# A change to a kernel

A Trainium2 kernel in raw Bass. Each change is traced through the code before it is run; then its result is given, and at the end why.

## The inputs

From the reference program:

~~~python
kernel_name = 'mk_decoder_postln_d1_seqx_r4_542f23'
~~~

The reference program's inputs, by name, type and shape:

~~~text
x: float32 [8, 512, 256]
ctx_1024: float32 [8, 512, 256]
L0_attn_Wqkv: float32 [256, 768]
L0_attn_Wout: float32 [256, 256]
L0_xattn_w_q: float32 [256, 256]
L0_xattn_b_q: float32 [256]
L0_xattn_w_k: float32 [256, 256]
L0_xattn_b_k: float32 [256]
L0_xattn_w_v: float32 [256, 256]
L0_xattn_b_v: float32 [256]
L0_xattn_w_o: float32 [256, 256]
L0_xattn_b_o: float32 [256]
L0_ffn_gate_w: float32 [8, 256]
L0_ffn_we_gate: float32 [8, 256, 256]
L0_ffn_we_up: float32 [8, 256, 256]
L0_ffn_we_down: float32 [8, 256, 256]
L0_ffn_ws_gate: float32 [512, 256]
L0_ffn_ws_up: float32 [512, 256]
L0_ffn_ws_down: float32 [256, 512]
~~~

## The kernel

This version passes the check below. Parts that the changes do not touch are left out, as marked.

~~~python
import concourse.bass as bass
from concourse import mybir
from contextlib import ExitStack
import numpy as np
F32 = mybir.dt.float32
F32R = mybir.dt.float32r
ALU = mybir.AluOpType
ACT = mybir.ActivationFunctionType
AX = mybir.AxisListType
P = 128
B, T, D = 8, 512, 256
H, HD = 16, 16
TT = T // P
FC = D // P
# ... lines 15 to 48 left out
ORDER = [task for half in (FIRST, SECOND) for s in sorted(TASKS[half]) for task in TASKS[half][s]
# ... lines 50 to 55 left out
    return b * PER[kind] + n + 1
def wait_alone(eng, s, value, met, least):
# ... lines 58 to 64 stand in the diff
        def sem(name):
            return ctx.enter_context(nc.semaphore(name))
        w = sb("w", [P, 2, FC, NW], F32R)
        ident = sb("ident", [P, P])
        trig = sb("trig", [P, 2, T])
        bcol = sb("bcol", [P, 3, FC])
        bo = sb("bo", [P, D])
        xin = sb("xin", [P, TT, D])
        raw = sb("raw", [P, FC, T])
        xf = sb("xf", [P, 2, FC, T], F32R)
        cf = sb("cf", [P, 2, FC, T], F32R)
        nf = cf
        ot = sb("ot", [P, NG, T])
        on = sb("on", [P, TT, D])
        res = sb("res", [P, TT, D])
        rot = res[:, :, :].rearrange("p (a u) d -> p a (u d)", a=2)
        cosq = sb("cosq", [P, 2, T])
# ... lines 82 to 90 left out
        st6 = sb("st6", [P, TT, 6])
# ... lines 92 to 94 left out
        eps = sb("eps", [P, TT, 1])
        zeros = sb("zeros", [P, ROW])
# ... lines 97 to 102 left out
        raw_w = [sem("raw_w0"), sem("raw_w1")]
        w_hi, w_ready, consts = sem("w_hi"), sem("w_ready"), sem("consts")
        consts_dma = sem("consts_dma")
        in_sem = {n: sem(f"{n}_in") for n in ("x", "c", "xin")}
        job_done = {k: sem(f"{k}_done") for k in PER if k not in ("x", "c")}
        read = {k: sem(f"{k}_read") for k in job_done}
        hi_done = {k: sem(f"{k}_hi") for k in SPLIT}
        lo_done = {k: sem(f"{k}_lo") if k in ("q", "k", "x", "c") else read[k] for k in SPLIT}
        sin_done = {k: sem(f"{k}_sin") for k in ("q", "k")}
        roped = {k: sem(f"{k}_roped") for k in ("q", "k")}
        self_out = [sem(f"self_out{m}") for m in range(FC)]
        ck_out, cq_out = sem("ck_out"), sem("cq_out")
        stack_in = [[sem(f"stack_in{a}{g}") for g in range(NG)] for a in range(2)]
        smax_done, max_done, st_done, exp_done, pv_done, oev_done = (
            [sem(f"{n}{a}") for a in range(2)] for n in ("smax", "max", "st", "exp", "pv", "oev"))
        mrow_in = [[sem(f"mrow_in{a}{g}") for g in range(2)] for a in range(2)]
        rden_done, stat_done, mv_done, var_done, rstd_done, ln_done = (
            [sem(f"{n}{a}") for a in range(2)] for n in ("rden", "stat", "mv", "var", "rstd", "ln"))
        x1b_done, x2_out, cleared = sem("x1b_done"), sem("x2_out"), sem("cleared")
# ... lines 122 to 160 left out
        def _(sp):
            for a in (SELF, CROSS):
                sp.dma_start(staged_w(a), w_att[:, :, columns(a)]).then_inc(raw_w[a], 16)
            sp.dma_start(trig[:, :, :], tables).then_inc(consts_dma, 16)
            sp.dma_start(bcol[:, :, :], b_cols).then_inc(consts_dma, 16)
            sp.dma_start(bo[:, :], bo_rows).then_inc(consts_dma, 16)
# ... lines 167 to 173 left out
            def stack(inst, before, g):
                a, b = inst
                m, rows = g // 2, slice(64 * (g % 2), 64 * (g % 2) + 64)
# ... lines 177 to 188 left out
                for r, (qp, kp) in enumerate(((HI, HI), (HI, LO), (LO, HI))):
                    for s, part in ((0, qp), (1, kp)):
                        if a == SELF:
                            src = hbm_self[m, rows, 2 * s + part, :]
                        else:
# ... lines 194 to 199 stand in the diff
                    wait_alone(sp, *ready, consts_dma, 48)
                sp.dma_start(dst, src[b, :, :, :]).then_inc(in_sem[name], 16)
            def half(h, k):
                cur, nxt, prv = instances(h, k)
                last = cur or prv
                if h == SECOND and isinstance(k, int) and k == -1:
                    sp.wait_ge(consts, 7)
# ... lines 207 to 210 left out
                if h == FIRST:
                    if exists(k + 1):
                        load("x", raw[:, :, :], xT, k + 1, (lo_done["c"], upto("c", k - 1, 0)) if exists(k - 1) else None)
                    if exists(k):
                        load("xin", xin[:, :, :], x, k, (read["w0"], upto("w0", k - 1, 1)) if exists(k - 1) else None)
                elif exists(k):
                    load("c", raw[:, :, :], cT, k, (lo_done["x"], upto("x", k + 1 if exists(k + 1) else k, 0)))
                for s in range(STEPS):
# ... lines 219 to 221 left out
                    if h == FIRST and s == 3 and exists(k - 1):
                        sp.wait_ge(lo_done["ck"], upto("ck", k - 1, 1))
                        sp.dma_start(hbm_ck, stage[:, :, 2:4, :].bitcast(F32)).then_inc(ck_out, 16)
                        sp.wait_ge(lo_done["cq"], upto("cq", k - 1, 1))
                        sp.dma_start(hbm_cq, stage[:, :, 0:2, :].bitcast(F32)).then_inc(cq_out, 16)
                    if h == SECOND and s in (3, 5) and exists(k + 1):
                        m = (s - 3) // 2
                        sp.wait_ge(lo_done["k"], upto("k", k + 1, m))
                        sp.dma_start(hbm_self[m], stage[:, m, :, :].bitcast(F32)).then_inc(self_out[m], 16)
# ... lines 231 to 236 stand in the diff
                    if nxt and s % TT == 0 and s:
# ... lines 238 to 244 stand in the diff
            pool.wait_ge(consts, 1)
            nc.gpsimd.affine_select(out=ident[:, :], in_=ident[:, :], compare_op=ALU.not_equal, fill=1.0,
                                    base=0, pattern=[[-1, P]], channel_multiplier=1).then_inc(consts, 1)
            nc.gpsimd.memset(mhalf[:, :, :], -0.5).then_inc(consts, 1)
            nc.gpsimd.memset(eps[:, :, :], EPS).then_inc(consts, 1)
            nc.gpsimd.memset(one[:, :], 1.0).then_inc(consts, 1)
            nc.gpsimd.memset(zeros[:, :], 0.0).then_inc(consts, 1)
            nc.gpsimd.memset(qk[0:96, 1, :, :].bitcast(F32), 0.0).then_inc(consts, 1)
            pool.wait_ge(consts, 7)
            pool.wait_ge(consts_dma, 48)
            def split_lo(kind, b, n, out, value, high):
                pool.wait_ge(hi_done[kind], upto(kind, b, n))
                nc.gpsimd.tensor_tensor(out, value, high.bitcast(F32), ALU.subtract).then_inc(lo_done[kind], 1)
            def half(h, k):
                for s in range(STEPS):
                    for kind, n, b in tasks(h, s, k):
# ... lines 261 to 275 left out
                        if kind in ("w0", "w1"):
                            a, at = int(kind[1]), slice(2 * n, 2 * n + 2)
# ... lines 278 to 291 left out
        def _(act):
            act.wait_ge(consts, 5)
# ... lines 294 to 365 left out
            def half(h, k):
# ... lines 367 to 370 left out
                for s in range(STEPS):
                    for kind, n, b in tasks(h, s - 1, k):
                        task(kind, n, b, cur, prv)
                    for j in range(HG):
                        if cur:
# ... lines 376 to 382 left out
                            nc.scalar.activation(prob[:, s % 2, j, :], ps_sc[:, (HG * s + j) % NSC, :],
                                                 ACT.Exp, scale=HD ** -0.5).then_inc(exp_done[a], 1)
# ... lines 385 to 390 left out
        def _(dve):
# ... lines 392 to 398 left out
            def split_lo(kind, b, n, out, high, bias=None, value=None):
                value = bank(kind, n) if value is None else value
                dve.wait_ge(hi_done[kind], upto(kind, b, n))
                if bias is None:
                    ins = nc.vector.tensor_tensor(out, value, high.bitcast(F32), ALU.subtract)
                else:
                    ins = nc.vector.scalar_tensor_tensor(out=out, in0=value, scalar=bias, in1=high.bitcast(F32),
                                                         op0=ALU.add, op1=ALU.subtract)
                ins.then_inc(read[kind], 1)
# ... lines 408 to 417 left out
            def task(kind, n, b):
# ... lines 419 to 458 left out
                if kind in ("w0", "w1"):
                    a, at = int(kind[1]), slice(2 * n, 2 * n + 2)
# ... lines 461 to 472 left out
                    nc.vector.tensor_tensor(res[:, at, :], bank(kind, n).rearrange("p (t n) -> p t n", t=2),
                                            (x1b if a else xin)[:, at, :], ALU.add).then_inc(read[kind], 1)
                    dve.wait_ge(read[kind], upto(kind, b, n))
                    for t in (2 * n, 2 * n + 1):
                        nc.vector.bn_stats(st6[:, t, :], res[:, t, :]).then_inc(stat_done[a], 1)
                    for t in (2 * n, 2 * n + 1):
                        wait_alone(dve, stat_done[a], b * TT + t + 1, w_hi, 1)
                        nc.vector.bn_aggr(mv[:, t, :], st6[:, t, :]).then_inc(mv_done[a], 1)
# ... lines 481 to 502 left out
        def _(pe):
            pe.wait_ge(w_ready, 2)
            pe.wait_ge(consts, 7)
# ... lines 506 to 513 left out
            def free_bank(kind, n, k):
                at = [t[:2] for t in ORDER].index((kind, n)) - 2
# ... lines 516 to 629 left out
NE = 8
# ... lines 631 to 633 left out
I = 256
IC = I // P
CAP = -(-5 * B * T * 2 // (4 * NE))
PLACES = NE * CAP
CH = 256
CT = CH // P
NCH = CAP // CH
CHUNKS = NE * NCH
CLEAR = PLACES // (B * P)
assert CAP % CH == 0 and NE % 2 == 0 and NCH >= 4
# ... lines 644 to 648 left out
TOKENS = B * T
ROW_W, ROW_N = D, D + NE
ROW = D + 2 * NE
PICKS = 3
KEPT = NCH
HELD = 3
EARLY = 2
# ... lines 656 to 661 stand in the diff
            return ctx.enter_context(nc.sbuf_tensor(name, shape, dt))
        def sem(name):
            return ctx.enter_context(nc.semaphore(name))
# ... lines 665 to 668 left out
        ident = sb("ident2", [P, P])
        before = sb("before", [P, P], BF16)
        ones = sb("ones", [P, P], BF16)
        idx = sb("idx", [P, 2, TT, NE])
# ... lines 673 to 682 stand in the diff
        hf = sb("hf", [P, 2, 2, IC, T], F32R)
        ym = sb("ym", [P, MARGIN, TT, D])
        st6 = sb("st62", [P, 2, TT, 6])
# ... lines 686 to 691 left out
        prod = sb("prod", [P, 2, TT, NE])
        place2 = sb("place2", [P, 2, TT])
# ... lines 694 to 700 stand in the diff
        ys = sb("ys", [P, NCH, CT, D])
        with nc.sbuf_tensor("we", [P, 3, 2, 3, FC, I], F32R) as shared_room:
            w0, w2, w3 = (shared_room[:, k, :, :, :, :] for k in range(3))
        weights = (w0, w1[:, :, :, :, :], w2, w3)
        sums_room = sb("totals", [P, 9, TT, D])
        def total(n):
            return sums_room[:, n, :, :]
        ps_gu = ctx.enter_context(nc.psum_tensor("ps_gu", [P, 4, T], F32))
        ps_dn = ctx.enter_context(nc.psum_tensor("ps_dn", [P, 2, T], F32))
        ps_t = ctx.enter_context(nc.psum_tensor("ps_t", [P, 2, T], F32))
        logits = ps_t[:, 1, 0:TT * NE].rearrange("p (t e) -> p t e", t=TT)
        counts = ps_t[:, 1, P:P + (TT + 1) * NE].rearrange("p (t e) -> p t e", e=NE)
        w_in = [sem("w_in0"), sem("w_in1")]
        wg_in, idx_in = sem("wg_in"), sem("idx_in")
        w_hi, w_lo, consts, ready = sem("we_hi"), sem("we_lo"), sem("consts2"), sem("ready")
        x_in = [sem(f"x2_in{q}") for q in range(HELD)]
        xt_done, xhi_done, xlo_done = sem("xt2_done"), sem("xhi_done"), sem("xlo_done")
        logits_done, shift_done, exp_done, step_done, cnt_done = (
            sem("logits_done"), sem("shift_done"), sem("rexp_done"), sem("step_done"), sem("cnt_done"))
        gu_done, silu_done, h_done, hhi_done, hlo_done = (
            sem("gu_done"), sem("silu_done"), sem("h_done"), sem("hhi_done"), sem("hlo_done"))
# ... lines 722 to 732 stand in the diff
            sem("both_done"), sem("total_done"), sem("moments_done"), sem("rstd2d"), sem("norm_done"))
        out_done = sem("out_done")
        TURNS, NJ = B * FC, len(JOBS)
        PER_BLOCK = 16 * 2 * TT
        block = ctx.enter_context(nc.Block())
        def after(eng, s, value):
            if not (isinstance(value, int) and value <= 0):
                eng.wait_ge(s, value)
        def by_pairs(eng, count, body, unit=1):
            def pair(k):
                for j in range(2 * unit):
                    body(k, j)
            pair(0)
            if count > 4 * unit:
                with eng.Fori(1, count // (2 * unit) - 1) as k:
                    pair(k)
            pair(count // (2 * unit) - 1)
        def chunk_of(kk, j):
            return 2 * NCH * kk + j
        def is_chunk(g):
            return not isinstance(g, int) or 0 <= g < CHUNKS
        def of_job(j, c):
# ... lines 755 to 760 stand in the diff
                return None
            n = e + 1 + NSHARED
            par = (j // NCH + 1) % 2
            return n, par, (kk + 1 if par else kk + 2) + 1
        even_rows = sums[0:TOKENS, :].rearrange("(i t p) d -> i p t d", t=TT, p=P)
        odd_rows = x2[0:TOKENS, :].rearrange("(i t p) d -> i p t d", t=TT, p=P)
        @block.sync
        def _(sp):
            def load_block(i):
                sp.dma_start(xin[:, i % HELD, :, 0:D], odd_rows[i]).then_inc(x_in[i % HELD], 16)
# ... lines 771 to 775 left out
            sp.dma_start(idx[:, :, :, :], index).then_inc(idx_in, 16)
            sp.dma_start(tok[:, :, :], numbers[:, 0:TT, :]).then_inc(idx_in, 16)
            sp.dma_start(spare[:, :, :, :].rearrange("p c t o -> p (c t) o"), numbers[:, TT:, :]).then_inc(idx_in, 16)
            load_block(1)
            load_weights(1, EXPERTS[1])
            load_block(2)
# ... lines 782 to 788 stand in the diff
                    load_block(i + HELD)
# ... lines 790 to 811 stand in the diff
                    load_weights((j // NCH + 3) % 2, e + 3)
            by_pairs(sp, CHUNKS, chunk, NCH)
            def load_even(n):
                sp.dma_start(total(n), even_rows[JOBS[B + n][0]]).then_inc(even_in[n // 3], 16)
            def load_odd(n):
# ... lines 817 to 823 stand in the diff
                sp.wait_ge(added[c], 16 * CT * NE)
            for n in range(HELD):
# ... lines 826 to 828 left out
            for n in range(B):
# ... lines 830 to 832 left out
                if n >= 2:
                    sp.wait_ge(norm_done, TT * (n - 1))
                    sp.dma_start(out[JOBS[B + n - 2][0], :, :, :], total(n - 2)).then_inc(out_done, 16)
            for n in range(B - 2, B):
                sp.wait_ge(norm_done, TT * (n + 1))
                sp.dma_start(out[JOBS[B + n][0], :, :, :], total(n)).then_inc(out_done, 16)
            sp.wait_ge(out_done, 16 * B)
        @block.gpsimd
        def _(pool):
            nc.gpsimd.memset(ident[:, :], 0.0).then_inc(consts, 1)
            nc.gpsimd.memset(before[:, :], 1.0).then_inc(consts, 1)
# ... lines 844 to 858 stand in the diff
                pool.wait_ge(step_done, (i + 1) * ROUTE_STEPS)
                for t in range(TT):
                    for c in range(2):
                        nc.gpsimd.indirect_dma_start(
                            rows_x, bass.IndirectOffsetOnAxis(ap=scat[:, q, c, t:t + 1], axis=0), xin[:, q, t, :],
                            None, bounds_check=PLACES - 1, oob_is_err=False).then_inc(scattered[q], 16)
            def add(kk, j):
# ... lines 866 to 874 stand in the diff
                        ys[:, c, t, :], None, bounds_check=TOKENS + CAP - 1, oob_is_err=True, compute_op=ALU.add) \
# ... lines 876 to 882 stand in the diff
                pool.wait_ge(odd_in[n % HELD], 16 * (n // HELD + 1))
                nc.gpsimd.tensor_tensor(total(n), total(n), xin[:, n % HELD, :, 0:D], ALU.add).then_inc(both_done, 1)
            for n in range(2):
                both(n)
            for n in range(B):
# ... lines 888 to 890 left out
                pool.wait_ge(moments_done, 2 * TT * (n + 1))
# ... lines 892 to 894 left out
                nc.gpsimd.tensor_tensor(rstd[:, q, :, :], mv[:, q, :, 1:2], eps[:, :, :], ALU.add).then_inc(rstd_done, 1)
# ... lines 896 to 902 left out
        def _(act):
            act.wait_ge(wg_in, 16)
            nc.scalar.activation(wg[:, HI, :, :], wgraw[:, :, :], ACT.Copy).then_inc(w_hi, 1)
            def split_hi(at, par, loaded):
                act.wait_ge(w_in[par], 16 * loaded)
                nc.scalar.activation(weights[at][:, HI, :, :, :].rearrange("p a f i -> p (a f i)"),
                                     wraw[:, par, :, :, :].rearrange("p a f i -> p (a f i)"),
                                     ACT.Copy).then_inc(w_hi, 1)
# ... lines 911 to 921 stand in the diff
                    act.wait_ge(h_done, of_job(j - 1, c))
                nc.scalar.activation(sg[:, c, :], ps_gu[:, 2 * c, :], ACT.Silu).then_inc(silu_done, 1)
            def h_hi(j, c):
# ... lines 925 to 947 stand in the diff
                gate(i, 0)
                if i + 1 < B:
                    x_hi(i + 1, 1)
                h_hi(i, 0)
# ... lines 952 to 958 stand in the diff
            for j in range(B, LATE):
# ... lines 960 to 962 left out
                keep(j - 1)
# ... lines 964 to 1001 stand in the diff
            by_pairs(act, CHUNKS, chunk, NCH)
            def norm(n):
                act.wait_ge(rstd_done, 4 * n + 4)
                for t in range(TT):
                    nc.scalar.activation(total(n)[:, t, :], total(n)[:, t, :], ACT.Identity, scale=rstd[:, n % 2, t, :],
                                         bias=shift[:, n % 2, t, :]).then_inc(norm_done, 1)
            weigh(CHUNKS - 2, 0, NCH - 2, NE - 1)
            for j in range(LATE, NJ):
                for c in range(IC):
                    gate(j, c)
# ... lines 1012 to 1023 stand in the diff
            nc.vector.memset(sel[:, TT, :], 0.0)
# ... lines 1025 to 1028 left out
            def split_lo(at, par, n):
                dve.wait_ge(w_hi, n + 2)
                nc.vector.tensor_tensor(weights[at][:, LO, :, :, :].rearrange("p a f i -> p (a f i)"),
                                        wraw[:, par, :, :, :].rearrange("p a f i -> p (a f i)"),
                                        weights[at][:, HI, :, :, :].rearrange("p a f i -> p (a f i)").bitcast(F32),
                                        ALU.subtract).then_inc(w_lo, 1)
            def x_lo(i, f):
                dve.wait_ge(xhi_done, i * FC + f + 1)
                nc.vector.tensor_tensor(xf[:, i, LO, f, :], ps_t[:, 0, :], xf[:, i, HI, f, :].bitcast(F32),
# ... lines 1038 to 1042 left out
            dve.wait_ge(idx_in, 48)
# ... lines 1044 to 1083 left out
            def place(i):
# ... lines 1085 to 1087 left out
                step(v.tensor_tensor(pos, counts[:, 0:TT, :], carry[:, :, :].to_broadcast([P, TT, NE]), ALU.add))
                v.tensor_tensor(carry[:, :, :], carry[:, :, :], counts[:, TT:TT + 1, :], ALU.add).then_inc(ready, 1)
                step(v.tensor_scalar(past, pos, float(CAP), float(PLACES), ALU.is_ge, ALU.mult))
                step(v.tensor_tensor(pos, pos, first_place, ALU.add))
                step(v.tensor_tensor(pos, pos, past, ALU.add))
                step(v.tensor_tensor(prod[:, :, :, :].rearrange("p c t e -> p c (t e)"),
                                     choice[:, :, :, :].rearrange("p c t e -> p c (t e)"),
                                     pos.rearrange("p t e -> p (t e)").unsqueeze(1).to_broadcast([P, 2, TT * NE]),
                                     ALU.mult))
                step(v.tensor_reduce(place2[:, :, :].rearrange("p c t -> p (c t)"),
                                     prod[:, :, :, :].rearrange("p c t e -> p (c t) e"), axis=AX.X, op=ALU.add))
# ... lines 1099 to 1101 left out
                step(v.tensor_copy(xin[:, q, :, ROW_W:ROW_W + NE], weight))
                step(v.tensor_copy(xin[:, q, :, ROW_N:ROW_N + 1], tok[:, :, :]))
                step(v.tensor_scalar(tok[:, :, :], tok[:, :, :], float(T), 0.0, ALU.add, ALU.add))
# ... lines 1105 to 1111 stand in the diff
                    dve.wait_ge(hlo_done, of_job(j - 1, c))
                nc.vector.tensor_tensor(h[:, c, :], ps_gu[:, 2 * c + 1, :], sg[:, c, :], ALU.mult).then_inc(h_done, 1)
            def h_lo(j, c):
                dve.wait_ge(hhi_done, of_job(j, c))
# ... lines 1116 to 1118 left out
            for i in range(B):
                if i + 1 < B:
                    x_lo(i + 1, 0)
                product(i, 0)
                if i + 1 < B:
# ... lines 1124 to 1148 stand in the diff
            def chunk_lo(g, p):
                dve.wait_ge(xhi_done, TURNS + g + 1)
                x_part = xf[:, B - 2 + p, :, :, 0:CH]
                nc.vector.tensor_tensor(x_part[:, LO, :, :], ps_t[:, p, :].rearrange("p (f t) -> p f t", f=FC),
                                        x_part[:, HI, :, :].bitcast(F32), ALU.subtract).then_inc(xlo_done, 1)
# ... lines 1154 to 1163 stand in the diff
                nc.vector.tensor_tensor(hf[:, p, LO, :, 0:CH], h[:, p, :].rearrange("p (c t) -> p c t", c=IC),
                                        hf[:, p, HI, :, 0:CH].bitcast(F32), ALU.subtract).then_inc(hlo_done, 1)
                nxt = split_next(kk, j)
# ... lines 1167 to 1183 stand in the diff
                    dve.wait_ge(moments_done, 2 * TT * n + TT + t)
                    nc.vector.bn_aggr(mv[:, q, t, :], st6[:, q, t, :]).then_inc(moments_done, 1)
            for j in range(LATE, NJ):
# ... lines 1187 to 1197 stand in the diff
                    for k, (a, b) in enumerate(parts):
                        ins = nc.tensor.matmul(o, l(a), r(b), start=(n == 0 and k == 0),
                                               stop=(n == len(pairs) - 1 and k == len(parts) - 1))
                return ins
            def turn(i, f):
                if f == 0:
                    pe.wait_ge(x_in[i % HELD], 16 * (i // HELD + 1))
                after(pe, xlo_done, i * FC + f)
                for t in range(TT):
                    ins = nc.tensor.transpose(ps_t[:, 0, P * t:P * t + P], xin[:, i % HELD, t, P * f:P * f + P],
                                              ident[:, :])
                ins.then_inc(xt_done, 1)
# ... lines 1210 to 1216 left out
            def gate_up(j, c):
                i, n = JOBS[j]
                for kind in range(2):
                    read = h_done if kind else silu_done
                    if j == LATE:
                        pe.wait_ge(read, of_chunk(CHUNKS - 2 + c))
                    elif j:
                        pe.wait_ge(read, of_job(j - 1, c))
                    products(ps_gu[:, 2 * c + kind, :],
                             [(lambda a, f=f: weights[n][:, a, kind, f, P * c:P * c + P], lambda b, f=f: xf[:, i, b, f, :])
                              for f in range(FC)]).then_inc(gu_done, 1)
            def down(j):
                i, n = JOBS[j]
# ... lines 1230 to 1238 stand in the diff
                                       [(lambda a, c=c: hf[:, j % 2, a, c, t:t + P], lambda b, c=c: weights[n][:, b, 2, c, :])
                                        for c in range(IC)])
                    ins.then_inc(dn_done, 1)
            def score(i):
                pe.wait_ge(xlo_done, i * FC + FC)
                after(pe, ready, i + 2)
# ... lines 1245 to 1253 left out
            for i in range(B):
# ... lines 1255 to 1261 left out
                    turn(i + 1, 1)
                gate_up(i, 1)
# ... lines 1264 to 1271 stand in the diff
                    pe.wait_ge(xlo_done, TURNS)
                    pe.wait_ge(ready, B + 2)
# ... lines 1274 to 1296 stand in the diff
                for kind in range(2):
                    pe.wait_ge(h_done if kind else silu_done, of_chunk(g - 2))
                    for c in range(IC):
# ... lines 1300 to 1306 stand in the diff
            for j in range(B, LATE):
# ... lines 1308 to 1314 stand in the diff
            chunk_down(CHUNKS - 1, (CHUNKS - 1) % 2, 3)
            gate_up(LATE, 1)
            for j in range(LATE + 1, NJ):
# ... lines 1318 to 1320 left out
            down(NJ - 1)
SCRATCH = {"x2": [TOKENS + CAP, D], "hbm_self": [FC, P, SLOTS, T], "hbm_ck": [P, FC, 2, T], "hbm_cq": [P, FC, 2, T],
# ... lines 1323 to 1329 stand in the diff
    f = {k: np.asarray(v) for k, v in inp.items()}
    def by_token(a):
        return np.ascontiguousarray(a.reshape(a.shape[0], TT, P, D).transpose(0, 2, 1, 3))
    def by_feature(a):
        return np.ascontiguousarray(a.transpose(0, 2, 1).reshape(a.shape[0], FC, P, T).transpose(0, 2, 1, 3))
    def col(b):
        return b.reshape(FC, P).transpose(1, 0)
    w_all = np.concatenate([f["L0_attn_Wqkv"], f["L0_attn_Wout"]]
                           + [f[f"L0_xattn_w_{n}"].T for n in ("q", "k", "v", "o")], axis=1)
    inv_freq = (1.0 / np.float32(10000.0) ** (np.arange(0, HD, 2, dtype=np.float32) / np.float32(HD))).astype(np.float32)
    angle = np.arange(T, dtype=np.float32)[None, :] * inv_freq[np.arange(P) % (HD // 2)][:, None]
    sign = np.where(np.arange(P) % 2 == 0, -1.0, 1.0).astype(np.float32)[:, None]
    def shared(a):
        return a.reshape(NSHARED, I, D)
    gate = np.concatenate([f["L0_ffn_we_gate"], shared(f["L0_ffn_ws_gate"])]).transpose(0, 2, 1)
    up = np.concatenate([f["L0_ffn_we_up"], shared(f["L0_ffn_ws_up"])]).transpose(0, 2, 1)
    down = np.concatenate([f["L0_ffn_we_down"].transpose(0, 2, 1), shared(f["L0_ffn_ws_down"].T)])
# ... lines 1347 to 1360 left out
def kernel(**inputs):
# ... lines 1362 to 1367 left out
    scratch = {n: nc.dram_tensor(n, s, F32, kind="Internal").ap() for n, s in SCRATCH.items()}
# ... lines 1369 to 1372 left out
~~~

## The check

Each version is built for the chip and then run in the instruction-level simulator with its race detector on. The run must end, and the outputs must be finite and agree with the reference within bounds. A version can fail by a data race, a semaphore race, a deadlock, NaN or inf, wrong values, a read of memory that it has not written, or a refusal by the build. The simulator fills memory that was never written with NaN and refuses most reads of bytes that still belong to an earlier tile.

## Change 1, to the kernel above

~~~diff
--- before.py
+++ after.py
@@ -58,7 +58,7 @@
     value = value if isinstance(value, int) else eng.snap(eng.to_reg(value))
     eng.wait_ge(met, least)
     eng.wait_ge(s, value)
-def attention_phase(nc, x, xT, cT, w_att, tables, b_cols, bo_rows, x2, hbm_self, hbm_ck, hbm_cq, slots_x):
+def attention_phase(nc, x, xT, cT, w_att, tables, b_cols, bo_rows, x2, hbm_self, hbm_ck, hbm_cq, slots_x, sums):
     with ExitStack() as ctx:
         def sb(name, shape, dt=F32):
             return ctx.enter_context(nc.sbuf_tensor(name, shape, dt))
@@ -194,6 +194,7 @@
                             src = (hbm_ck if s else hbm_cq)[rows, m, part, :]
                         sp.dma_start(qk[HD * r:HD * r + HD, s, HG * g:HG * g + HG, :].bitcast(F32),
                                      src.rearrange("(h d) t -> d h t", d=HD)).then_inc(stack_in[a][g], 16)
+            spare_rows = [rows[B * T:, :].rearrange("(k p a) d -> k p a d", k=B, p=SPARE_P) for rows in (sums, x2)]
             shares = slots_x.rearrange("g p t d -> (g p t) d").rearrange("(k p a) d -> k p a d", k=B, p=P)
             def load(name, dst, src, b, ready):
                 if ready is not None:
@@ -231,6 +232,9 @@
                     if h == FIRST and s == 10 and exists(k):
                         sp.dma_start(shares[k, :, :, :], zeros[:, :].unsqueeze(1).to_broadcast([P, CLEAR, ROW])) \
                             .then_inc(cleared, 16)
+                        for rows in spare_rows:
+                            sp.dma_start(rows[k, :, :, :], zeros[0:SPARE_P, 0:D].unsqueeze(1).to_broadcast([SPARE_P, SPARE_A, D])) \
+                                .then_inc(cleared, 16)
                     if h == FIRST and s == 13 and exists(k - 2):
                         wait_alone(sp, ln_done[CROSS], (k - 2) * TT + TT, consts_dma, 48)
                         sp.dma_start(x2_rows[k - 2, :, :, :], res[:, :, :]).then_inc(x2_out, 16)
@@ -238,7 +242,7 @@
                         stack(nxt, last, s // TT - 1)
             every_period(sp, half)
             sp.wait_ge(x2_out, B * 16)
-            sp.wait_ge(cleared, B * 16)
+            sp.wait_ge(cleared, 3 * B * 16)
         @block.gpsimd
         def _(pool):
             nc.gpsimd.memset(ident[:, :], 0.0).then_inc(consts, 1)
@@ -656,6 +660,8 @@
 JOBS = [(i, 0) for i in range(B)] + [(i, 1) for i in range(B - EARLY, B)] + [(i, 1) for i in range(B - EARLY)]
 LATE = B + EARLY
 MARGIN = 4
+SPARE_P = 32
+SPARE_A = CAP // (B * SPARE_P)
 def moe_phase(nc, x2, slots_x, sums, w_moe, w_gate, index, numbers, out):
     with ExitStack() as ctx:
         def sb(name, shape, dt=F32):
@@ -673,10 +679,10 @@
         mhalf = sb("mhalf2", [P, TT, 1])
         mone = sb("mone", [P, TT, 1])
         eps = sb("eps2", [P, TT, 1])
+        warm = sb("warm", [P, 2, B])
         xin = sb("x2in", [P, HELD, TT, ROW])
         tok = sb("tok", [P, TT, 1])
         spare = sb("spare", [P, NCH, CT, 1])
-        zrow = sb("zrow", [P, D])
         xf = sb("x2f", [P, B, 2, FC, T], F32R)
         sg = sb("sg", [P, 2, T])
         h = sb("h", [P, 2, T])
@@ -694,7 +700,7 @@
         scat = sb("scat", [P, HELD, 2, TT], U32)
         sel = sb("sel", [P, TT + 1, NE], BF16)
         carry = sb("carry", [P, 1, NE])
-        xs = sb("xs", [P, 2, CT, ROW])
+        xs = sb("xs", [P, NCH, CT, ROW])
         cw = sb("cw", [P, KEPT, CT, 1])
         extra = sb("extra", [P, CT, 1])
         dest = sb("dest", [P, KEPT, CT], U32)
@@ -722,11 +728,9 @@
         dn_done, ym_done = sem("dn_done"), sem("ym_done")
         sums_out = [sem("sums_out0"), sem("sums_out1")]
         scattered = [sem(f"scattered{q}") for q in range(HELD)]
-        xs_in = [sem("xs_in0"), sem("xs_in1")]
-        cgu_done = sem("cgu_done")
-        cdn_done, cy_done, picked = sem("cdn_done"), sem("cy_done"), sem("picked")
+        xs_in = [sem(f"xs_in{c}") for c in range(NCH)]
+        picked = sem("picked")
         added = [sem(f"added{c}") for c in range(NCH)]
-        spare_in = sem("spare_in")
         even_in = [sem(f"even_in{s}") for s in range(3)]
         odd_in = [sem(f"odd_in{n}") for n in range(HELD)]
         both_done, total_done, moments_done, rstd_done, norm_done = (
@@ -755,6 +759,14 @@
             return 2 * j + c + 1 + (CHUNKS if j >= LATE else 0)
         def of_chunk(g):
             return 2 * LATE + g + 1
+        def gu_of_job(j, k):
+            return 4 * j + k + 1 + (2 * CHUNKS if j >= LATE else 0)
+        def gu_of_chunk(g, k):
+            return 4 * LATE + 2 * g + k + 1
+        def out_of_job(j, pair):
+            return 2 * j + pair + 1 + (CT * CHUNKS if j >= LATE else 0)
+        def out_of_chunk(g, t):
+            return 2 * LATE + CT * g + t + 1
         def split_next(kk, j):
             e, c = 2 * kk + j // NCH, j % NCH
             if c != 2 or (isinstance(e, int) and not 1 <= e < NE - 1):
@@ -782,7 +794,7 @@
             sp.wait_ge(w_lo, 1)
             load_weights(2, EXPERTS[2])
             for i in range(B):
-                sp.wait_ge(ym_done, 2 * i + 2)
+                sp.wait_ge(ym_done, out_of_job(i, 1))
                 sp.dma_start(even_rows[i], ym[:, i % MARGIN, :, :]).then_inc(sums_out[i % 2], 16)
                 if i + HELD < B:
                     sp.wait_ge(scattered[i % HELD], PER_BLOCK * (i // HELD + 1))
@@ -790,22 +802,19 @@
                 if i < 3:
                     sp.wait_ge(w_lo, i + 2)
                     load_weights(i + 3, EXPERTS[i + 3])
-                if i == 4:
-                    for rows in (sums, x2):
-                        sp.dma_start(rows[TOKENS:, :].rearrange("(p a) d -> p a d", p=P),
-                                     zrow[:, :].unsqueeze(1).to_broadcast([P, CAP // P, D])).then_inc(spare_in, 16)
-            def load_chunk(g, p):
-                sp.dma_start(xs[:, p, :, :], slots_x[g]).then_inc(xs_in[p], 16)
+            def load_chunk(g, c):
+                sp.dma_start(xs[:, c, :, :], slots_x[g]).then_inc(xs_in[c], 16)
             for i in range(B - HELD, B):
                 sp.wait_ge(scattered[i % HELD], PER_BLOCK * (i // HELD + 1))
-            load_chunk(0, 0)
-            load_chunk(1, 1)
+            for g in range(NCH - 1):
+                load_chunk(g, g)
             def chunk(kk, j):
                 g = chunk_of(kk, j)
-                if is_chunk(g + 2):
-                    wait_alone(sp, picked, PICKS * (g + 1), idx_in, 48)
-                    wait_alone(sp, xt_done, TURNS + g + 1, idx_in, 48)
-                    load_chunk(g + 2, j % 2)
+                if is_chunk(g + NCH - 1):
+                    if is_chunk(g - 1):
+                        wait_alone(sp, picked, PICKS * g, idx_in, 48)
+                        wait_alone(sp, xt_done, TURNS + g, idx_in, 48)
+                    load_chunk(g + NCH - 1, (j - 1) % NCH)
                 e = 2 * kk + j // NCH
                 if j % NCH == 3 and (not isinstance(e, int) or 1 <= e < NE - 3):
                     wait_alone(sp, w_lo, e + 2 + NSHARED, idx_in, 48)
@@ -817,7 +826,7 @@
                 sp.dma_start(xin[:, n % HELD, :, 0:D], odd_rows[JOBS[B + n][0]]).then_inc(odd_in[n % HELD], 16)
             for c in range(NCH):
                 sp.wait_ge(added[c], 16 * CT * (NE - 1))
-            sp.wait_ge(cdn_done, CHUNKS - NCH)
+            sp.wait_ge(dn_done, of_chunk(CHUNKS - NCH - 1))
             for n in range(6):
                 load_even(n)
             for c in range(NCH):
@@ -844,15 +853,14 @@
             nc.gpsimd.memset(ones[:, :], 1.0).then_inc(consts, 1)
             nc.gpsimd.memset(mhalf[:, :, :], -0.5).then_inc(consts, 1)
             nc.gpsimd.memset(eps[:, :, :], EPS).then_inc(consts, 1)
-            nc.gpsimd.memset(zrow[:, :], 0.0).then_inc(consts, 1)
             nc.gpsimd.memset(xin[:, :, :, D:ROW], 0.0).then_inc(consts, 1)
             nc.gpsimd.memset(mone[:, :, :], -1.0).then_inc(consts, 1)
-            pool.wait_ge(consts, 8)
+            pool.wait_ge(consts, 7)
             nc.gpsimd.affine_select(out=ident[:, :], in_=ident[:, :], compare_op=ALU.not_equal, fill=1.0,
                                     base=0, pattern=[[-1, P]], channel_multiplier=1).then_inc(consts, 1)
             nc.gpsimd.affine_select(out=before[:, :], in_=before[:, :], compare_op=ALU.is_gt, fill=0.0,
                                     base=0, pattern=[[1, P]], channel_multiplier=-1).then_inc(consts, 1)
-            pool.wait_ge(consts, 10)
+            pool.wait_ge(consts, 9)
             rows_x = slots_x.rearrange("g p t d -> (g p t) d")
             for i in range(B):
                 q = i % HELD
@@ -866,9 +874,9 @@
                 g, c, e = chunk_of(kk, j), j % NCH, 2 * kk + j // NCH
                 if c == 0 and is_chunk(g - 2 * NCH):
                     for n in range(NCH):
-                        wait_alone(pool, added[n], 16 * CT * (e - 1), consts, 10)
-                wait_alone(pool, picked, PICKS * (g + 1), consts, 10)
-                wait_alone(pool, cy_done, CT * (g + 1), consts, 10)
+                        wait_alone(pool, added[n], 16 * CT * (e - 1), consts, 9)
+                wait_alone(pool, picked, PICKS * (g + 1), consts, 9)
+                wait_alone(pool, ym_done, out_of_chunk(g, CT - 1), consts, 9)
                 for t in range(CT):
                     nc.gpsimd.indirect_dma_start(
                         x2 if j // NCH else sums, bass.IndirectOffsetOnAxis(ap=dest[:, c, t:t + 1], axis=0),
@@ -876,7 +884,6 @@
                         .then_inc(added[c], 16)
             for q in range(2):
                 pool.wait_ge(sums_out[q], 16 * (B // 2))
-            pool.wait_ge(spare_in, 32)
             by_pairs(pool, CHUNKS, add, NCH)
             def both(n):
                 pool.wait_ge(even_in[n // 3], 16 * (2 if n // 3 == 2 else 3))
@@ -911,11 +918,13 @@
             def x_hi(i, f):
                 act.wait_ge(xt_done, i * FC + f + 1)
                 nc.scalar.activation(xf[:, i, HI, f, :], ps_t[:, 0, :], ACT.Copy).then_inc(xhi_done, 1)
+            def table(function, i):
+                nc.scalar.activation(warm[:, int(function == ACT.Exp), i:i + 1], eps[:, 0, :], function)
             def scores(i):
                 act.wait_ge(shift_done, i + 1)
                 nc.scalar.activation(r32[:, 1, :, :], r32[:, 0, :, :], ACT.Exp).then_inc(exp_done, 1)
             def gate(j, c):
-                act.wait_ge(gu_done, 4 * j + 2 * c + 1)
+                act.wait_ge(gu_done, gu_of_job(j, 2 * c))
                 if j == LATE:
                     act.wait_ge(h_done, of_chunk(CHUNKS - 2 + c))
                 elif j:
@@ -925,23 +934,26 @@
                 act.wait_ge(h_done, of_job(j, c))
                 if c == 0:
                     if j in (LATE, LATE + 1):
-                        act.wait_ge(cdn_done, CHUNKS - 1 + j - LATE)
-                    else:
-                        after(act, dn_done, 2 * (j - 1))
+                        act.wait_ge(dn_done, of_chunk(CHUNKS - 2 + j - LATE))
+                    elif j >= 2:
+                        act.wait_ge(dn_done, of_job(j - 2, 1))
                 nc.scalar.activation(hf[:, j % 2, HI, c, :], h[:, c, :], ACT.Copy).then_inc(hhi_done, 1)
             def keep(j):
                 for pair in range(2):
-                    act.wait_ge(dn_done, 2 * j + pair + 1)
+                    act.wait_ge(dn_done, of_job(j, pair))
                     if pair == 0 and MARGIN <= j < B + MARGIN:
                         act.wait_ge(sums_out[j % 2], 16 * ((j - MARGIN) // 2 + 1))
                     if pair == 0 and j >= B + MARGIN:
-                        act.wait_ge(total_done, j - MARGIN - B + 1)
+                        act.wait_ge(total_done, 2 * (j - MARGIN - B + 1))
                     nc.scalar.activation(ym[:, j % MARGIN, 2 * pair:2 * pair + 2, :].rearrange("p t d -> p (t d)"),
                                          ps_dn[:, pair, :], ACT.Copy).then_inc(ym_done, 1)
             for f in range(FC):
                 x_hi(0, f)
             split_hi(0, 0, 1)
+            act.wait_ge(consts, 9)
+            table(ACT.Exp, 0)
             scores(0)
+            table(ACT.Silu, 0)
             for i in range(B):
                 if i + 1 < B:
                     x_hi(i + 1, 0)
@@ -952,7 +964,9 @@
                 gate(i, 1)
                 h_hi(i, 1)
                 if i + 1 < B:
+                    table(ACT.Exp, i + 1)
                     scores(i + 1)
+                    table(ACT.Silu, i + 1)
                     keep(i)
                 if 1 <= i + 1 < 4:
                     split_hi(i + 1, (i + 1) % 2, (i + 1) // 2 + 1)
@@ -964,38 +978,38 @@
             def chunk_hi(g, p):
                 act.wait_ge(xt_done, TURNS + g + 1)
                 if is_chunk(g - 2):
-                    act.wait_ge(cgu_done, 2 * (g - 1))
+                    act.wait_ge(gu_done, gu_of_chunk(g - 2, 1))
                 else:
-                    act.wait_ge(gu_done, 4 * (LATE - 1 + g))
+                    act.wait_ge(gu_done, gu_of_job(LATE - 2 + g, 3))
                 nc.scalar.activation(xf[:, B - 2 + p, HI, :, 0:CH], ps_t[:, p, :].rearrange("p (f t) -> p f t", f=FC),
                                      ACT.Copy).then_inc(xhi_done, 1)
             def weigh(g, p, c, e):
-                act.wait_ge(cdn_done, g + 1)
+                act.wait_ge(dn_done, of_chunk(g))
                 act.wait_ge(picked, PICKS * (g + 1))
                 after(act, added[c], 16 * CT * e)
                 for t in range(CT):
                     nc.scalar.activation(ys[:, c, t, :], ps_dn[:, p, D * t:D * t + D], ACT.Copy,
-                                         scale=cw[:, c, t, :]).then_inc(cy_done, 1)
+                                         scale=cw[:, c, t, :]).then_inc(ym_done, 1)
             def chunk(kk, j):
                 g, p = chunk_of(kk, j), j % 2
                 if is_chunk(g - 2):
                     weigh(g - 2, p, (j - 2) % NCH, 2 * kk + (j - 2) // NCH)
                 if is_chunk(g + 1):
                     chunk_hi(g + 1, 1 - p)
-                act.wait_ge(cgu_done, 2 * g + 1)
+                act.wait_ge(gu_done, gu_of_chunk(g, 0))
                 act.wait_ge(h_done, of_chunk(g - 2))
                 nc.scalar.activation(sg[:, p, :], ps_gu[:, 2 * p, :], ACT.Silu).then_inc(silu_done, 1)
                 act.wait_ge(h_done, of_chunk(g))
                 if is_chunk(g - 2):
-                    act.wait_ge(cdn_done, g - 1)
+                    act.wait_ge(dn_done, of_chunk(g - 2))
                 else:
-                    act.wait_ge(dn_done, 2 * (LATE - 1 + g))
+                    act.wait_ge(dn_done, of_job(LATE - 2 + g, 1))
                 nc.scalar.activation(hf[:, p, HI, :, 0:CH], h[:, p, :].rearrange("p (c t) -> p c t", c=IC),
                                      ACT.Copy).then_inc(hhi_done, 1)
                 nxt = split_next(kk, j)
                 if nxt:
                     n, par, loaded = nxt
-                    act.wait_ge(cdn_done, g - 2)
+                    act.wait_ge(dn_done, of_chunk(g - 3))
                     split_hi(2 + par, par, loaded)
             chunk_hi(0, 0)
             keep(LATE - 1)
@@ -1012,12 +1026,17 @@
                     h_hi(j, c)
                     if j == LATE and c == 0:
                         weigh(CHUNKS - 1, 1, NCH - 1, NE - 1)
+                    n = 2 * (j - LATE - 2) + c - 2
+                    if n >= 0 and c == 0:
+                        norm(n)
                 if j > LATE:
                     keep(j - 1)
-                for n in {13: (0, 1), 14: (2, 3), 15: (4,)}.get(j, ()):
+                if n >= 0 and c == 1:
                     norm(n)
+            for n in range(4, 6):
+                norm(n)
             keep(NJ - 1)
-            for n in range(5, B):
+            for n in range(6, B):
                 norm(n)
         @block.vector
         def _(dve):
@@ -1105,7 +1124,7 @@
                 assert done[0] == ROUTE_STEPS, done
             def product(j, c):
                 dve.wait_ge(silu_done, of_job(j, c))
-                dve.wait_ge(gu_done, 4 * j + 2 * c + 2)
+                dve.wait_ge(gu_done, gu_of_job(j, 2 * c + 1))
                 if j == LATE:
                     dve.wait_ge(hlo_done, of_chunk(CHUNKS - 2 + c))
                 elif j:
@@ -1124,25 +1143,25 @@
                     x_lo(i + 1, 1)
                 h_lo(i, 0)
                 place(i)
+                if 1 <= i < 4:
+                    split_lo(i, i % 2, i)
                 product(i, 1)
                 h_lo(i, 1)
                 if i + 1 < B:
                     choose(i + 1)
-                if 1 <= i + 1 < 4:
-                    split_lo(i + 1, (i + 1) % 2, i + 1)
             for j in range(B, LATE):
                 for c in range(IC):
                     product(j, c)
                     h_lo(j, c)
-            def pick(g, p, c, e, rounds):
+            def pick(g, c, e):
                 after(dve, added[c], 16 * CT * e)
-                dve.wait_ge(xs_in[p], 16 * rounds)
+                dve.wait_ge(xs_in[c], 16 * (e + 1))
                 if is_chunk(g - 1):
                     dve.wait_ge(picked, PICKS * g)
-                number_of = xs[:, p, :, ROW_N:ROW_N + 1]
+                number_of = xs[:, c, :, ROW_N:ROW_N + 1]
                 nc.vector.scalar_tensor_tensor(out=extra[:, :, :], in0=number_of, scalar=0.0, in1=spare[:, c, :, :],
                                                op0=ALU.is_equal, op1=ALU.mult).then_inc(picked, 1)
-                nc.vector.tensor_copy(cw[:, c, :, :], xs[:, p, :, bass.ds(ROW_W + e, 1)]).then_inc(picked, 1)
+                nc.vector.tensor_copy(cw[:, c, :, :], xs[:, c, :, bass.ds(ROW_W + e, 1)]).then_inc(picked, 1)
                 dve.wait_ge(picked, PICKS * g + 1)
                 nc.vector.scalar_tensor_tensor(out=dest[:, c, :].unsqueeze(2), in0=number_of, scalar=float(TOKENS),
                                                in1=extra[:, :, :], op0=ALU.add, op1=ALU.add).then_inc(picked, 1)
@@ -1154,10 +1173,10 @@
             def chunk(kk, j):
                 g, p = chunk_of(kk, j), j % 2
                 if is_chunk(g + 1):
-                    pick(g + 1, 1 - p, (j + 1) % NCH, 2 * kk + (j + 1) // NCH, NCH * kk + (j + 1) // 2 + 1)
+                    pick(g + 1, (j + 1) % NCH, 2 * kk + (j + 1) // NCH)
                     chunk_lo(g + 1, 1 - p)
                 dve.wait_ge(silu_done, of_chunk(g))
-                dve.wait_ge(cgu_done, 2 * g + 2)
+                dve.wait_ge(gu_done, gu_of_chunk(g, 1))
                 dve.wait_ge(hlo_done, of_chunk(g - 2))
                 nc.vector.tensor_tensor(h[:, p, :], ps_gu[:, 2 * p + 1, :], sg[:, p, :], ALU.mult).then_inc(h_done, 1)
                 dve.wait_ge(hhi_done, of_chunk(g))
@@ -1167,17 +1186,20 @@
                 if nxt:
                     n, par, loaded = nxt
                     split_lo(2 + par, par, n)
-            pick(0, 0, 0, 0, 1)
+            pick(0, 0, 0)
             chunk_lo(0, 0)
             by_pairs(dve, CHUNKS, chunk, NCH)
             def moments(n):
                 q = n % 2
                 dve.wait_ge(both_done, n + 1)
-                dve.wait_ge(ym_done, 2 * (B + n) + 2)
-                nc.vector.tensor_tensor(total(n), total(n), ym[:, (B + n) % MARGIN, :, :], ALU.add).then_inc(total_done, 1)
-                dve.wait_ge(total_done, n + 1)
-                for t in range(TT):
-                    nc.vector.bn_stats(st6[:, q, t, :], total(n)[:, t, :]).then_inc(moments_done, 1)
+                for pair in range(2):
+                    dve.wait_ge(ym_done, out_of_job(B + n, pair))
+                    mine = total(n)[:, 2 * pair:2 * pair + 2, :]
+                    nc.vector.tensor_tensor(mine, mine, ym[:, (B + n) % MARGIN, 2 * pair:2 * pair + 2, :], ALU.add) \
+                        .then_inc(total_done, 1)
+                    dve.wait_ge(total_done, 2 * n + pair + 1)
+                    for t in range(2 * pair, 2 * pair + 2):
+                        nc.vector.bn_stats(st6[:, q, t, :], total(n)[:, t, :]).then_inc(moments_done, 1)
                 if n >= 2:
                     dve.wait_ge(norm_done, TT * (n - 1))
                 for t in range(TT):
@@ -1187,11 +1209,14 @@
                 for c in range(IC):
                     product(j, c)
                     h_lo(j, c)
-                for n in {12: (0, 1), 13: (2,), 14: (3, 4), 15: (5, 6, 7)}.get(j, ()):
-                    moments(n)
+                    n = 2 * (j - LATE - 2) + c - 1
+                    if n >= 0:
+                        moments(n)
+            for n in range(6, B):
+                moments(n)
         @block.tensor
         def _(pe):
-            pe.wait_ge(consts, 10)
+            pe.wait_ge(consts, 9)
             def products(o, pairs):
                 parts = ((HI, HI), (HI, LO), (LO, HI))
                 for n, (l, r) in enumerate(pairs):
@@ -1230,9 +1255,9 @@
                 pe.wait_ge(hlo_done, of_job(j, IC - 1))
                 for pair in range(2):
                     if j == LATE:
-                        pe.wait_ge(cy_done, CT * (CHUNKS - 1 + pair))
+                        pe.wait_ge(ym_done, out_of_chunk(CHUNKS - 2 + pair, CT - 1))
                     else:
-                        after(pe, ym_done, 2 * (j - 1) + pair + 1)
+                        after(pe, ym_done, out_of_job(j - 1, pair) if j else 0)
                     for half in range(2):
                         t = P * (2 * pair + half)
                         ins = products(ps_dn[:, pair, D * half:D * half + D],
@@ -1264,8 +1289,8 @@
                 if i + 1 < B:
                     score(i + 1)
                     down(i)
-            def chunk_turn(g, p, rounds):
-                pe.wait_ge(xs_in[p], 16 * rounds)
+            def chunk_turn(g, p, c, e):
+                pe.wait_ge(xs_in[c], 16 * (e + 1))
                 if is_chunk(g - 2):
                     pe.wait_ge(xlo_done, TURNS + g - 1)
                 else:
@@ -1274,23 +1299,23 @@
                 for f in range(FC):
                     for t in range(CT):
                         at = CH * f + P * t
-                        ins = nc.tensor.transpose(ps_t[:, p, at:at + P], xs[:, p, t, P * f:P * f + P], ident[:, :])
+                        ins = nc.tensor.transpose(ps_t[:, p, at:at + P], xs[:, c, t, P * f:P * f + P], ident[:, :])
                 ins.then_inc(xt_done, 1)
             def chunk_down(g, p, at):
                 pe.wait_ge(hlo_done, of_chunk(g))
                 if is_chunk(g - 2):
-                    pe.wait_ge(cy_done, CT * (g - 1))
+                    pe.wait_ge(ym_done, out_of_chunk(g - 2, CT - 1))
                 else:
-                    pe.wait_ge(ym_done, 2 * (LATE - 1) + g + 1)
+                    pe.wait_ge(ym_done, out_of_job(LATE - 1, g))
                 for t in range(CT):
                     ins = products(ps_dn[:, p, D * t:D * t + D],
                                    [(lambda a, c=c: hf[:, p, a, c, P * t:P * t + P], lambda b, c=c: weights[at][:, b, 2, c, :])
                                     for c in range(IC)])
-                ins.then_inc(cdn_done, 1)
+                ins.then_inc(dn_done, 1)
             def chunk(kk, j):
                 g, p, at = chunk_of(kk, j), j % 2, 2 + j // NCH
                 if is_chunk(g + 1):
-                    chunk_turn(g + 1, 1 - p, NCH * kk + (j + 1) // 2 + 1)
+                    chunk_turn(g + 1, 1 - p, (j + 1) % NCH, 2 * kk + (j + 1) // NCH)
                 pe.wait_ge(xlo_done, TURNS + g + 1)
                 if j % NCH == 0:
                     pe.wait_ge(w_lo, 2 * kk + j // NCH + NSHARED + 1)
@@ -1300,7 +1325,7 @@
                         ins = products(ps_gu[:, 2 * p + kind, CH * c:CH * c + CH],
                                        [(lambda a, f=f: weights[at][:, a, kind, f, P * c:P * c + P],
                                          lambda b, f=f: xf[:, B - 2 + p, b, f, 0:CH]) for f in range(FC)])
-                    ins.then_inc(cgu_done, 1)
+                    ins.then_inc(gu_done, 1)
                 if is_chunk(g - 1):
                     chunk_down(g - 1, 1 - p, 2 + (j - 1) % (2 * NCH) // NCH)
             pe.wait_ge(w_lo, 2)
@@ -1308,7 +1333,7 @@
                 for c in range(IC):
                     gate_up(j, c)
                 down(j - 1)
-            chunk_turn(0, 0, 1)
+            chunk_turn(0, 0, 0, 0)
             down(LATE - 1)
             by_pairs(pe, CHUNKS, chunk, NCH)
             gate_up(LATE, 0)
@@ -1323,7 +1348,8 @@
            "slots_x": [CHUNKS, P, CT, ROW], "sums": [TOKENS + CAP, D]}
 def program(nc, ap, scratch, out):
     attention_phase(nc, ap["x"], ap["xT"], ap["cT"], ap["w_att"], ap["tables"], ap["b_cols"], ap["bo_rows"],
-                    scratch["x2"], scratch["hbm_self"], scratch["hbm_ck"], scratch["hbm_cq"], scratch["slots_x"])
+                    scratch["x2"], scratch["hbm_self"], scratch["hbm_ck"], scratch["hbm_cq"], scratch["slots_x"],
+                    scratch["sums"])
     moe_phase(nc, scratch["x2"], scratch["slots_x"], scratch["sums"], ap["w_moe"], ap["w_gate"], ap["index"],
               ap["numbers"], out)
 def layout(inp):
~~~

### Trace

1. Hunks in order.
- `attention_phase` gains `sums`. `spare_rows` views the rows past `B * T` of `sums` and `x2`. Two zero DMAs per period are added on `cleared`, with final wait `3 * B * 16`.
- `SPARE_P`, `SPARE_A` are added. `warm` is added, `zrow` removed, and `xs` goes from 2 to `NCH` slots with `xs_in` per slot.
- `cgu_done`, `cdn_done`, `cy_done` fold into `gu_done`, `dn_done`, `ym_done`, through `gu_of_*`, `of_*`, `out_of_*`.
- SP: `spare_in` DMAs are removed, `load_chunk` runs `NCH - 1` ahead, and waits are renamed.
- Pool: one memset fewer (consts 7 and 9), renamed waits, `spare_in` wait removed.
- ACT: `table` warm-ups, renamed waits, `total_done` doubled, `norm` calls spread over the late jobs.
- DVE: `split_lo` moved, `pick` by slot, `moments` in halves and called per `(j, c)`.
- PE: renamed waits, `chunk_turn` by slot.

2. Constants: `CAP` = ceil(5·8·512·2/32) = 1280, `CH` = 256, `NCH` = 5, `CT` = 2, `CHUNKS` = 40, `IC` = 2. `JOBS` has 8 + 2 + 6 = 16 entries, so `LATE` = 10 and `NJ` = 16.

3. Do the spare rows match? 1280 = 8·32·5, and `SPARE_A` = 1280/256 = 5. The source `zeros[0:SPARE_P, 0:D]` lies inside `ROW` = 272 and becomes [32, 5, 256], the same as the destination. Rows from 4096 up are disjoint from `x2_rows`. There are 24 DMAs of 16, which is 384 = `3 * B * 16`. `sp.wait_ge(consts, 7)` at k = -1 covers the memset of `zeros`. Both tensors are therefore cleared before the second phase, so removing `spare_in` costs nothing.

4. Space: one chunk of `xs` is 2·272·4 = 2176 bytes, so growth is 6528 − 1024 (`zrow`) + 64 (`warm`) = 5568 bytes. The largest buffers are `we` 36864, `w1` and `wraw` about 12288 each, `xf` 65536, `hf` and `ym` 16384 each, `xin` 13056, `sg` and `h` 8192, `ys` 10240, `xs` 10880: 202112 bytes. The Trainium skill's SBUF page gives about 208 KiB usable, 212992 bytes. Some 10 KiB is left for the small buffers; several declarations are left out, so the total is not exact, but the small ones printed are at most hundreds of bytes each.

5. Slot rotation: `load_chunk(g + NCH - 1, (j - 1) % NCH)`. At g = 0, chunk 4 enters slot 4, never used. At g = 1, chunk 5 enters slot 0 after `picked` ≥ 3 and `xt_done` ≥ `TURNS + 1`, so both readers of chunk 0 are finished. At g = 12 (kk = 1, j = 2), chunk 16 enters slot 1 after chunk 11. At g = 35, chunk 39 enters slot 4. Readers wait for `16 * (e + 1)`, and chunk g is load e + 1 of its slot. A later load cannot start before both readers finish, so this closes.

6. Merged counters. `dn_done`: 20 from jobs 0 to 9, 40 from chunks, then the late jobs; `of_chunk(g)` = 21 + g and `of_job(10, 0)` = 61 agree. `gu_done`: 40, then 80, then the rest; `gu_of_chunk(0, 0)` = 41 and `gu_of_job(10, 0)` = 121 agree. `ym_done`: 20, then 80; `out_of_chunk(39, 1)` = 100 and `out_of_job(10, 0)` = 101. ACT issues `weigh(39)` inside j = 10 and `keep(10)` at j = 11, the same order. Each counter has one incrementing engine, so no foreign increment can meet a wait.

7. Does moving `split_lo` deadlock? SP at i = 0 loads block 3 and then waits `w_lo` ≥ 2. DVE supplies that in iteration 1, whose `x_lo(2, ...)` needs only block 2, loaded beforehand. SP at i = 1 waits for 3, supplied in DVE iteration 2, which needs block 3. No cycle.

8. `table` reads `eps[:, 0, :]` after `consts` ≥ 9; printed Pool increments are 7 memsets and 2 selects, so 9 is reached. Each call writes its own column of `warm`, and nothing printed reads it.

9. Half-block `moments`: `total_done` reaches 2n + 2 for block n. `keep(12)` waits 2, after block 0's reads of `ym[0]`. `keep(15)` waits 8, after block 3. These counts hold if each block is handled once.

10. Is each block handled once on DVE? `n = 2 * (j - LATE - 2) + c - 1`, with a call when n ≥ 0. j = 12 gives −1 and 0. j = 13 gives 1 and 2. j = 14 gives 3 and 4. j = 15 gives 5 and 6. Then `for n in range(6, B)` calls 6 and 7. So `moments(6)` runs twice. Nothing in its body skips a repeated block.

11. The same question on ACT, with `n = 2 * (j - LATE - 2) + c - 2`. j = 13 gives `norm(0)` and `norm(1)`. j = 14 gives 2 and 3. j = 15 gives 4 and 5. Then `for n in range(4, 6)` runs `norm(4)` and `norm(5)` again. The old table ended at 15 with `(4,)`, confirming that j = 15 is reached. In total `norm_done` gets 40 increments, not 32.

12. Is the late part reached, or does it hang first? At j = 15, c = 0, `norm(4)` waits `rstd_done` 20, from `moments(4)` in DVE's j = 14. That needs `keep(12)` (ACT j = 13) and `norm_done` ≥ 12, from `norm(2)` in ACT's j = 14. `moments(5)` needs `keep(13)` and `norm(3)`, both at the end of ACT's j = 14. The first `moments(6)` needs `keep(14)` and `norm_done` ≥ 20, given by the first `norm(4)`. No cycle is printed.

13. What orders the second `moments(6)`? Its waits `both_done` 7, `ym_done`, `total_done` 13 and 14 are already met. It adds `ym` into `total(6)` again and rewrites `st6[:, 0]` and `mv[:, 0]`. Pool was released at `moments_done` 56 by the first call, and reads `mv[:, q, :, 1:2]` in its `rstd` add. The repeat's `bn_aggr` writes those bytes with no wait on Pool. The repeat's waits of 2·4·6 + 4 + t are also stale, so its `bn_aggr` is not held for its own `bn_stats`; the Vector page warns that program order does not make such a read safe.

14. What orders the second `norm(4)`? It waits only `rstd_done` ≥ 20, long met, then writes `total(4)` in place. SP, after `norm_done` ≥ 20 from the first `norm(4)`, issues `sp.dma_start(out[...], total(n - 2))` for n = 6, reading `total(4)`. ACT never waits on `out_done` here. Those accesses are unordered: an SBUF race. The extra increments also take `norm_done` past 28 early, so SP can read `total(6)` before its own `norm(6)`.

15. Weighing: counters, slot rotation and clearing hold. The duplicated blocks are certain on every schedule. Were the overlaps harmless in timing, `total(6)` would still hold `ym` twice and blocks 4 and 5 could be normalised twice, giving wrong values. The unordered accesses to `mv`, `st6` and `total(4)` come first, and the race detector is on. The forecast is a data race in the closing jobs, with wrong values second.

Verdict before the run: it fails with a data race (chance of passing: 4 in 100).

### Result

The version failed with a data race.

~~~text
RaceCondition: Single-core race (core 0)
WRITE(totals) without proper synchronization with prior op READ(totals) that updates out_done to 80, but this WRITE only waited on out_done >= 32. The prior op is SDMA packets on HWDGE queue of SP (qSPDynamicHW) engines 0,1,2,3,4,5,6,7,8,9,10,11,12,13,14,15 (#696 on engine 0).
Prior Instruction I-9652 :  SP DMACopy wait:S[norm_done]>=20 out=[dt.float32@out_set+262144:[[1024, 128], [1, 1024]]] in=[dt.float32@totals_set+4096:[[9216, 128], [1, 1024]]] queue=qSPDynamicHW mode=Copy oob_is_err=True cce_op=AluOpType.bypass single_packet=False ant_dge_precooked=True  update:S[out_done]+=16
Current Instruction I-11395 : ACT Activation wait:S[rstd2d]>=20 out=[dt.float32@totals_set+4096:[[9216, 128], [1, 256]]] in=[dt.float32@totals_set+4096:[[9216, 128], [1, 256]], dt.float32@shift_set:[[8, 128], [1, 1]], dt.float32@rstd2_set:[[8, 128], [1, 1]], 0] func=ActivationFunctionType.Identity  update:S[norm_done]++1
~~~

## Trying a fix

Steps 11 and 14 found it: I-9652 is SP's store of `total(4)` (`norm_done` >= 20, `out_done` to 80), and I-11395 is the repeated `norm(4)` (`rstd2d` >= 20, same `totals_set+4096`). Step 10's repeated `moments(6)` is the same slip and needs mending too.

~~~diff
--- before.py
+++ after.py
@@ -1034,6 +1034,4 @@
                 if n >= 0 and c == 1:
                     norm(n)
-            for n in range(4, 6):
-                norm(n)
             keep(NJ - 1)
             for n in range(6, B):
@@ -1213,5 +1211,5 @@
                     if n >= 0:
                         moments(n)
-            for n in range(6, B):
+            for n in range(7, B):
                 moments(n)
         @block.tensor
~~~

ACT then normalises blocks 0 to 5 in the late loop and 6 and 7 after `keep(NJ - 1)`; DVE handles 0 to 6 in its loop and 7 after it. `norm_done` ends at 32 and `moments_done` at 64. `moments(7)` needs `norm(5)` and `keep(15)`, both issued before `norm(6)`, so no cycle appears. Space is unchanged. The remaining risk is a second fault in the closing jobs, whose Pool lines are partly left out; that risk looks small. Chance of passing: 90 in 100.

The patched version passed the check.

The run confirms that both tails together pass; the patched version was not run on a chip. The patch cures the fault: each block now goes through `norm` and `moments` once. No wait is added, and the rest of the change, the calls spread over the late jobs included, stays. The `moments` edit was not run alone, so no run proves that hunk. The printed lines show no further place to mend.

## Why change 1 failed

`norm` works in place on `total(n)`. The Trainium skill's DMA page names the completion semaphore as the ordering that a kernel author has for a DMA. ACT does not wait for the completion of the store of `total(4)` before the repeated write (by the message it had waited only for `out_done` >= 32, and the store brings 80), so the write is safe only if `norm(4)` never runs again after `norm_done` reaches 20. Before the change the table of `moments` calls, and the table of `norm` calls with its tail, named each block once.

By the code a chip is harmed too (not run): `total(6)` receives `ym` twice. The eight extra `norm_done` increments let SP's wait for 28 pass before `norm(6)`. The eight extra `moments_done` increments bring 64, Pool's wait for block 7, before `moments(7)`.

The trace in hindsight. Steps 10, 11 and 14 decided it, and they hold: the repeated `norm(4)` against SP's store is the reported pair.

The second fault, `moments(6)` twice, is real in the code, but the message does not report it. The patched version lacks it, because the tail now begins at 7. Step 13 missed that the repeat also raises `moments_done` to 64, releasing Pool for block 7.

The patched version's pass settles that the buffers of step 4 fit and, for the simulator only, that the order of step 7 does not deadlock; both leaned partly on left-out lines.

To carry over. When a table of per-iteration calls is replaced by an index formula plus a tail loop, list every index that the formula yields through the last trip and check that the tail starts just after it. A repeated in-place step passes its stale waits and adds increments that release other engines early.
